# A change to a kernel

A Trainium2 kernel in raw Bass. Each change is traced through the code before it is run; then its result is given, and at the end why.

## The inputs

From the reference program:

~~~python
kernel_name = 'mk_xattn_seq_d2_seqx_r4_f3f353'
~~~

The reference program's inputs, by name, type and shape:

~~~text
x: float32 [8, 100, 512]
ctx_2048: float32 [8, 361, 512]
L0_xattn_w_q: float32 [512, 512]
L0_xattn_w_k: float32 [512, 512]
L0_xattn_w_v: float32 [512, 512]
L0_xattn_w_o: float32 [512, 512]
L0_xattn_alpha: float32 []
L1_xattn_ln1_scale: float32 [512]
L1_xattn_ln1_offset: float32 [512]
L1_xattn_wq1: float32 [512, 2048]
L1_xattn_bq1: float32 [2048]
L1_xattn_wk1: float32 [512, 2048]
L1_xattn_bk1: float32 [2048]
L1_xattn_wv1: float32 [512, 2048]
L1_xattn_bv1: float32 [2048]
L1_xattn_wo1: float32 [2048, 512]
L1_xattn_bo1: float32 [512]
L1_xattn_bias_k1: float32 [1, 1, 16, 128]
L1_xattn_bias_v1: float32 [1, 1, 16, 128]
L1_xattn_ln2_scale: float32 [512]
L1_xattn_ln2_offset: float32 [512]
L1_xattn_wq2: float32 [512, 2048]
L1_xattn_bq2: float32 [2048]
L1_xattn_wk2: float32 [512, 2048]
L1_xattn_bk2: float32 [2048]
L1_xattn_wv2: float32 [512, 2048]
L1_xattn_bv2: float32 [2048]
L1_xattn_wo2: float32 [2048, 512]
L1_xattn_bo2: float32 [512]
L1_xattn_bias_k2: float32 [1, 1, 16, 128]
L1_xattn_bias_v2: float32 [1, 1, 16, 128]
L1_xattn_ln_mlp_scale: float32 [512]
L1_xattn_ln_mlp_offset: float32 [512]
L1_xattn_w_fc1: float32 [512, 2048]
L1_xattn_b_fc1: float32 [2048]
L1_xattn_w_fc2: float32 [2048, 512]
L1_xattn_b_fc2: float32 [512]
~~~

## The kernel

This version passes the check below. Parts that the changes do not touch are left out, as marked.

~~~python
from contextlib import ExitStack
import numpy as np
import concourse.bass as bass
from concourse import mybir
F32 = mybir.dt.float32
F32R = mybir.dt.float32r
ACT = mybir.ActivationFunctionType
ALU = mybir.AluOpType
AX_X = mybir.AxisListType.X
P = 128
B, L, D = 8, 100, 512
S = 361
T = S + 1
H = 16
DC = D // P
HALVES = 2
NB = B // HALVES
N = NB * L
# ... lines 19 to 21 left out
LAYERS = 2
PAIRS = H // 2
STEPS = 2 * NB
# ... lines 25 to 28 left out
BQ, BK, BV, BIAS_K = range(4)
Y_BANKS = (0, 1, 0, 1, 0, 1, 2, 0)
WQ, WK, WV, WO = range(4)
SCALE_COL, OFFSET_COL, RES_COL = range(3)
def build(nc, xT_d, ctxT_d, ctx_d, l0w_d, alpha_d, pair_w_d, cols_d, rows_d, norm_d, mlp_w_d, mlp_b_d, out_d):
    with ExitStack() as ctx:
# ... lines 35 to 48 left out
        cols = sb("cols", [P, 4, LAYERS * H])
        bq_c, bk_c, bv_c = (sb(n, [P, 2]) for n in ("bq_c", "bk_c", "bv_c"))
        mlp_b = sb("mlp_b", [P, FB])
        mlp_b_c = sb("mlp_b_c", [P, 2])
        xT = sb("xT", [P, DC, N])
# ... lines 54 to 81 left out
        pT_hi, pT_lo = split("pT", [P, 3, 2, L])
# ... lines 83 to 85 left out
        vb_rows = sb("vb_rows", [1, 2, 2 * P])
        dv = sb("dv", [1, 2 * P])
        dv_hi, dv_lo = split("dvs", [1, 2 * P])
        psum = ctx.enter_context(nc.psum_tensor("psum", [P, 8, 512], F32))
        bank = [psum[:, j, :] for j in range(8)]
        K_BANK, S_BANK, PT_BANK, U_BANK, R_BANK = 0, 1, 2, 3, 5
        def sems(names):
            return [sem(n) for n in names.split()]
        const_ready, const0, x_ready = sems("const_ready const0 x_ready")
        x_ld, alpha_ld, cols_ld, ct_ld, cr_clear = sems("x_ld alpha_ld cols_ld ct_ld cr_clear")
        cr_ld = sem("cr_ld")
        l0w_ld = [sem(f"l0w_ld{j}") for j in range(4)]
# ... lines 98 to 104 stand in the diff
        wq_hi_s, wk_hi_s, wv_hi_s, wo_hi_s = sems("wq_hi_s wk_hi_s wv_hi_s wo_hi_s")
        wq_done, wk_done, wv_done, wo_done = sems("wq_done wk_done wv_done wo_done")
        vb_ld, dv_s, dv_hi_s, dv_lo_s = sems("vb_ld dv_s dv_hi_s dv_lo_s")
        bq_ready, bk_ready, bv_ready, kcol_hi, kcol_lo = sems("bq_ready bk_ready bv_ready kcol_hi kcol_lo")
        q_mm, q_hi_s, q_lo_s, k_mm, k_hi_s, k_lo_s = sems("q_mm q_hi_s q_lo_s k_mm k_hi_s k_lo_s")
        s_mm, s_max, s_neg, s_exp, s_rcp, s_norm = sems("s_mm s_max s_neg s_exp s_rcp s_norm")
        pt_mm, pt_hi_s, pt_lo_s, pb_s, u_mm, u_hi_s, u_lo_s = sems("pt_mm pt_hi_s pt_lo_s pb_s u_mm u_hi_s u_lo_s")
        o_mm, o_hi_s, o_lo_s, y_mm, y_add = sems("o_mm o_hi_s o_lo_s y_mm y_add")
        mstage_ld = [sem(f"mstage_ld{j}") for j in range(2)]
        mw_hi_s, w1_ready, w2_ready, mlp_b_ready = sems("mw_hi_s w1_ready w2_ready mlp_b_ready")
        g_mm, g_gelu, g_hi_s, g_lo_s, m_mm, m_add = sems("g_mm g_gelu g_hi_s g_lo_s m_mm m_add")
        landed = sem("landed")
        def wait(eng, s, base, local, first):
            if first and local <= 0:
                return
            eng.wait_ge(s, base + local)
        def chunk(ap, c):
# ... lines 122 to 127 stand in the diff
            body(0, True, False)
            with eng.Fori(1, PAIRS - 1) as pair:
                body(pair, False, False)
            body(PAIRS - 1, False, True)
        def x_is(half, blocks):
            return half * 4 + (blocks + 1)
        def steps_before(sb_, i, first):
            return (sb_, i, first) if i >= 0 else (sb_ - STEPS, i + STEPS, False)
        block = ctx.enter_context(nc.Block())
        @block.sync
        def _(sp):
            sp.dma_start(alpha_col[:, :], alpha_d.partition_broadcast(P)).then_inc(alpha_ld, 16)
            sp.dma_start(cols[:, :, :], cols_d).then_inc(cols_ld, 16)
            sp.dma_start(mlp_b[:, :], mlp_b_d).then_inc(landed, 16)
            with sp.Fori(0, HALVES) as half:
                sp.wait_ge(x_ready, x_is(half, 0))
                for b in range(NB):
                    if b >= 1:
                        sp.wait_ge(ct_lo_s, half * NB + b)
                    sp.dma_start(ct_stage[:, :, :], ctxT_d[bass.ds(half * NB + b, 1)].rearrange("o p c s -> (o p) c s"))\
                      .then_inc(ct_ld, 16)
                    if b >= 1:
                        sp.wait_ge(cr_lo_s, half * NB + b)
                    else:
                        sp.wait_ge(cr_clear, half + 1)
                    rows = ctx_d[bass.ds(half * NB + b, 1)].rearrange("o s d -> (o s) d")
                    sp.dma_start(cr_stage[1:CH, 0, :], rows[0:CH - 1, :]).then_inc(cr_ld, 16)
                    sp.dma_start(cr_stage[0:CH, 1, :], rows[CH - 1:2 * CH - 1, :]).then_inc(cr_ld, 16)
                    sp.dma_start(cr_stage[0:CH - 1, 2, :], rows[2 * CH - 1:S, :]).then_inc(cr_ld, 16)
                    if b == 0:
                        sp.wait_ge(landed, half * (16 * DC) + 16)
                        sp.dma_start(xT[:, :, :], xT_d[bass.ds(half, 1)].rearrange("o p c n -> (o p) c n")).then_inc(x_ld, 16)
                with sp.Fori(0, LAYERS) as l:
                    ph = half * LAYERS + l
                    sp.wait_ge(x_ready, half * 4 + l + 2)
                    sp.dma_start(norm_p[:, :, :], norm_d[bass.ds(l, 1)].rearrange("o p c k -> (o p) c k"))\
                      .then_inc(norm_ld, 16)
                    pg = ph * PAIRS
                    def load(slot, w, pair):
                        sp.dma_start(stage[slot][:, :, :],
                                     pair_w_d[bass.ds((l * PAIRS + pair) * 4 + w, 1)].rearrange("o p u n -> (o p) u n"))\
                          .then_inc(stage_ld[slot], 16)
                    def load_wo(pair):
                        sp.wait_ge(wv_done, (pg + pair) * 2 + 2)
                        load(0, WO, pair)
                        if not isinstance(pair, int) or pair > 0:
                            sp.wait_ge(dv_s, pg + pair)
                        sp.dma_start(vb_rows[:, :, :], rows_d[bass.ds(l * PAIRS + pair, 1)]).then_inc(vb_ld, 16)
                    load(1, WQ, 0)
                    sp.wait_ge(wq_done, pg * 2 + 2)
                    load(1, WK, 0)
                    def load_pair(pair, first, last):
                        if not first:
                            load_wo(pair - 1)
# ... lines 182 to 192 stand in the diff
                sp.dma_start(norm_p[:, :, :], norm_d[LAYERS]).then_inc(norm_ld, 16)
                def load_mlp(pair, first, last):
                    for u in range(2):
                        wait(sp, w2_ready, half * FB + pair * 2, u - 1, first)
                        sp.dma_start(stage[u][:, :, :],
                                     mlp_w_d[bass.ds(pair * 2 + u, 1)].rearrange("o p m n -> (o p) m n"))\
                          .then_inc(mstage_ld[u], 16)
                pairs(sp, load_mlp)
                for m in range(DC):
                    sp.wait_ge(m_add, half * FB * DC + (DC * (FB - 1) + m + 1))
                    sp.dma_start(out_d[bass.ds(half, 1), :, m, :].rearrange("o p n -> (o p) n"), xT[:, m, :])\
                      .then_inc(landed, 16)
            sp.wait_ge(landed, (HALVES * DC + 1) * 16)
        @block.gpsimd
        def _(pool):
            def copy(out, in_):
                return nc.gpsimd.tensor_tensor(out, in_, zero_col[0:in_.shape[0], :].broadcast_to(tuple(in_.shape)), ALU.add)
# ... lines 210 to 217 left out
            with pool.Fori(0, HALVES) as half:
# ... lines 219 to 224 left out
                with pool.Fori(0, LAYERS) as l:
                    ph = half * LAYERS + l
                    pool.wait_ge(x_ready, half * 4 + l + 2)
                    pg = ph * PAIRS
# ... lines 229 to 233 left out
                    def split_wq(pair, first):
                        pool.wait_ge(stage_ld[1], (pg + pair) * 32 + 16)
                        for u in range(2):
                            wait(pool, q_mm, (pg + pair) * 2, u - 1, first)
                            split_one(wq_hi[:, u, :], wq_lo[:, u, :], 1, u, wq_hi_s, wq_done, pair)
                    def split_wk(pair, first):
                        pool.wait_ge(stage_ld[1], (pg + pair) * 32 + 32)
                        for u in range(2):
                            wait(pool, k_mm, (pg + pair) * STEPS, u - 1, first)
                            split_one(wk_hi[:, u, :], wk_lo[:, u, :], 1, u, wk_hi_s, wk_done, pair)
                    def split_wv(pair, first):
                        pool.wait_ge(stage_ld[0], (pg + pair) * 32 + 16)
                        for u in range(2):
                            wait(pool, o_mm, (pg + pair) * 2, u - 1, first)
                            split_one(wv_hi[:, u, :], wv_lo[:, u, :], 0, u, wv_hi_s, wv_done, pair)
                    def split_wo(pair, u, first):
                        if u == 0:
                            pool.wait_ge(stage_ld[0], (pg + pair) * 32 + 32)
                        wait(pool, y_mm, (pg + pair) * 8, 4 * u, first)
                        split_one(wo_hi[:, :], wo_lo[:, :], 0, u, wo_hi_s, wo_done, pair)
                    def bias_rows(pair):
                        pool.wait_ge(vb_ld, (pg + pair) * 16 + 16)
                        nc.gpsimd.tensor_tensor(dv[:, :], vb_rows[:, 1, :], vb_rows[:, 0, :], ALU.subtract)\
                          .then_inc(dv_s, 1)
                        pool.wait_ge(dv_s, pg + pair + 1)
                        copy(dv_hi[:, :], dv[:, :]).then_inc(dv_hi_s, 1)
# ... lines 260 to 286 stand in the diff
                    for u in range(2):
                        pool.wait_ge(mstage_ld[u], half * (PAIRS * 16) + (pair * 16 + 16))
                        wait(pool, g_mm, fb, u - 1, first)
                        copy(wk_hi[:, u, :], stage[u][:, 0, :]).then_inc(mw_hi_s, 1)
                        pool.wait_ge(mw_hi_s, fb * 2 + (2 * u + 1))
                        nc.gpsimd.tensor_tensor(wk_lo[:, u, :], stage[u][:, 0, :], wk_hi[:, u, :].bitcast(F32),
                                                ALU.subtract).then_inc(w1_ready, 1)
                        if first and u == 0:
                            pool.wait_ge(n_lo, half * 6 + 6)
                        wait(pool, m_mm, fb * DC, (u - 1) * DC, first)
                        copy(w2_hi[:, u, :], stage[u][:, 1, :]).then_inc(mw_hi_s, 1)
                        pool.wait_ge(mw_hi_s, fb * 2 + (2 * u + 2))
# ... lines 299 to 302 left out
        def _(pe):
# ... lines 304 to 311 left out
            def single_head(half):
# ... lines 313 to 334 left out
                for b in range(NB):
# ... lines 336 to 338 left out
                    mm.then_inc(lp_mm, 1)
                    if b + 1 < NB:
                        scores0(b + 1)
                    pe.wait_ge(lp_lo, half * NB + (b + 1))
                    pe.wait_ge(cr_lo_s, half * NB + (b + 1))
                    if b >= 1:
                        pe.wait_ge(lu_lo, half * NB + b)
# ... lines 346 to 350 left out
                    mm.then_inc(lu_mm, 1)
                pe.wait_ge(lu_lo, half * NB + NB)
                for m in range(DC):
                    product(bank[m][:, 0:N], lambda c: chunk(vo_hi[:, c, :], m), lambda c: chunk(vo_lo[:, c, :], m),
                            lambda c: h_hi[:, c, :], lambda c: h_lo[:, c, :]).then_inc(ld_mm, 1)
            def norm_sums(k2):
                for n in range(2):
                    for c in range(DC):
                        mm = pe.matmul(bank[n][:, 0:NQ], mean_w[:, :], xT[:, c, piece(n)], start=(c == 0),
# ... lines 360 to 367 left out
            def layer(half, l):
                ph = half * LAYERS + l
# ... lines 370 to 372 left out
                def queries(pair2, u, r):
                    pe.wait_ge(wq_done, pair2 + (u + 1))
                    product(bank[R_BANK + r][:, 0:N], lambda c: chunk(wq_hi[:, u, :], c), lambda c: chunk(wq_lo[:, u, :], c),
                            lambda c: h_hi[:, c, :], lambda c: h_lo[:, c, :]).then_inc(q_mm, 1)
                def prob_rows(st, i, first):
                    pe.wait_ge(s_norm, st + (i + 1))
                    wait(pe, pt_lo_s, st, i, first)
                    for t, (t0, rows) in enumerate(CHUNKS):
                        mm = pe.transpose(bank[PT_BANK][0:rows, t * L:(t + 1) * L], prob[0:L, t0:t0 + rows],
                                          ident[0:L, 0:L])
                    mm.then_inc(pt_mm, 1)
                def attend(st, b, first):
                    pe.wait_ge(pt_lo_s, st + (2 * b + 2))
                    for m in range(DC):
                        if m % 2 == 0:
                            wait(pe, u_lo_s, st, 2 * b - 1 + m // 2, first)
                        out = bank[U_BANK + m // 2][:, (m % 2) * 2 * L:(m % 2 + 1) * 2 * L]
                        for t, (_, rows) in enumerate(CHUNKS):
                            mm = mm3(out, chunk(r_hi[0:rows, 3 * b + t, :], m), chunk(r_lo[0:rows, 3 * b + t, :], m),
                                     pT_hi[0:rows, t, :, :], pT_lo[0:rows, t, :, :], start=(t == 0), stop=(t == 2))
                        if m % 2 == 1:
                            mm.then_inc(u_mm, 1)
                def outputs(pg):
                    pe.wait_ge(u_lo_s, pg * STEPS)
                    pe.wait_ge(dv_lo_s, pg)
                    pe.wait_ge(pb_s, pg * NB)
                    for u in range(2):
                        pe.wait_ge(wv_done, pg * 2 - 1 + u)
                        out = bank[R_BANK + 1 + u][:, 0:N]
                        for c in range(DC):
                            mm3(out, chunk(wv_hi[:, u, :], c), chunk(wv_lo[:, u, :], c), u_hi[:, c, u, :], u_lo[:, c, u, :],
# ... lines 404 to 423 stand in the diff
                        if b == 0:
                            pe.wait_ge(wk_done, pg * 2 + (u + 1))
# ... lines 426 to 456 stand in the diff
                    if b == 0:
                        pe.wait_ge(kcol_lo, pg * 2 + (u + 1))
                        pe.wait_ge(q_lo_s, pg * 2 + (u + 1))
# ... lines 460 to 474 stand in the diff
                pe.wait_ge(n_lo, half * 6 + 6)
                def hidden(fb, u, first):
                    pe.wait_ge(w1_ready, fb + (u + 1))
                    wait(pe, g_gelu, fb, u - 1, first)
                    product(bank[u % 2][:, 0:N], lambda c: chunk(wk_hi[:, u % 2, :], c),
                            lambda c: chunk(wk_lo[:, u % 2, :], c), lambda c: h_hi[:, c, :], lambda c: h_lo[:, c, :])\
                        .then_inc(g_mm, 1)
                def mlp_steps(pair, first, last):
                    fb = half * FB + pair * 2
                    for u in range(2):
                        if not (last and u == 1):
# ... lines 486 to 488 left out
                        for m in range(DC):
                            wait(pe, m_add, fb * DC, (u - 1) * DC + m + 1, first)
# ... lines 491 to 494 left out
            with pe.Fori(0, HALVES) as half:
                pe.wait_ge(x_ready, x_is(half, 0))
                single_head(half)
                with pe.Fori(0, LAYERS) as l:
# ... lines 499 to 501 left out
        def _(act):
            def copy(out, in_):
                return nc.scalar.activation(out, in_, ACT.Copy)
            def single_head(half):
                for j in range(4):
                    act.dma_start(l0w[j][:, :, :], l0w_d[j]).then_inc(l0w_ld[j], 16)
                for b in range(NB):
# ... lines 509 to 512 left out
                    if b == 0:
                        act.wait_ge(x_ld, half * 16 + 16)
                        copy(h_hi[:, :, :], xT[:, :, :]).then_inc(x_hi_s, 1)
# ... lines 516 to 527 left out
                for b in range(NB):
                    act.wait_ge(lp_mm, half * NB + (b + 1))
                    copy(p0_hi[0:CH, :, :].rearrange("p t q -> p (t q)"), bank[6][0:CH, 0:3 * L]).then_inc(lp_hi, 1)
                    if b + 1 < NB:
                        exp0(b + 1)
                    act.wait_ge(lu_mm, half * NB + (b + 1))
                    copy(h_hi[:, :, batch(b)], bank[7][:, 0:DC * L].rearrange("p (m q) -> p m q", q=L)).then_inc(lu_hi, 1)
# ... lines 535 to 545 left out
            def layer(half, l):
                ph = half * LAYERS + l
                norm_act(half * 6 + l * 2)
                act.wait_ge(n_lo, half * 6 + l * 2 + 2)
                def exps(st, i, first):
                    act.wait_ge(s_neg, st + (i + 1))
                    wait(act, pt_mm, st, i, first)
# ... lines 553 to 555 left out
                def prob_hi(pg, i, first):
                    b, u = divmod(i, 2)
                    act.wait_ge(pt_mm, pg * STEPS + (i + 1))
                    if u == 0:
                        wait(act, pb_s, pg * NB, b, first)
                    copy(pT_hi[0:CH, :, u, :], bank[PT_BANK][0:CH, 0:3 * L].rearrange("p (t q) -> p t q", q=L))\
                        .then_inc(pt_hi_s, 1)
                def attended_hi(st, b):
                    for a in range(2):
                        act.wait_ge(u_mm, st + (2 * b + a + 1))
                        copy(u_hi[:, 2 * a:2 * a + 2, :, batch(b)],
                             bank[U_BANK + a][:, 0:4 * L].rearrange("p (m u q) -> p m u q", u=2, q=L)).then_inc(u_hi_s, 1)
                def outputs_hi(pg, u):
                    act.wait_ge(o_mm, pg * 2 - 1 + u)
                    if u == 0:
                        act.wait_ge(bv_ready, pg)
                    else:
                        act.wait_ge(y_mm, pg * 8 - 4)
                    nc.scalar.activation(o_hi[:, :], bank[R_BANK + 1 + u][:, 0:N], ACT.Identity,
                                         bias=bv_c[:, u:u + 1]).then_inc(o_hi_s, 1)
                def q_hi_of(pg, u, r):
                    act.wait_ge(q_mm, pg * 2 + (u + 1))
                    if u == 0:
                        act.wait_ge(bq_ready, pg + 1)
                    nc.scalar.activation(q_hi[:, u, :], bank[R_BANK + r][:, 0:N], ACT.Identity,
                                         bias=bq_c[:, u:u + 1]).then_inc(q_hi_s, 1)
                def pair_steps(pair, first, last):
                    pg = ph * PAIRS + pair
                    st = pg * STEPS
                    for i in range(STEPS):
                        u = i % 2
                        act.wait_ge(k_mm, st + (i + 1))
                        if i == 0:
                            act.wait_ge(bk_ready, pg + 1)
# ... lines 590 to 620 stand in the diff
                norm_act(half * 6 + 4)
                act.wait_ge(n_lo, half * 6 + 6)
                def mlp_act(pair, first, last):
                    fb = half * FB + pair * 2
                    for u in range(2):
                        act.wait_ge(g_mm, fb + (u + 1))
                        act.wait_ge(mlp_b_ready, fb + (u + 1))
                        wait(act, g_lo_s, fb, u - 1, first)
                        nc.scalar.activation(gelu[:, u, :], bank[u][:, 0:N], ACT.Gelu, bias=mlp_b_c[:, u:u + 1])\
                          .then_inc(g_gelu, 1)
                        act.wait_ge(g_gelu, fb + (u + 1))
                        wait(act, m_mm, fb * DC, DC * (u - 1), first)
# ... lines 633 to 635 left out
            with act.Fori(0, HALVES) as half:
                act.wait_ge(x_ready, x_is(half, 0))
                single_head(half)
                with act.Fori(0, LAYERS) as l:
# ... lines 640 to 642 left out
        def _(dve):
# ... lines 644 to 646 left out
            def low_biased(out, value, bias, hi):
                return nc.vector.scalar_tensor_tensor(out=out, in0=value, scalar=bias, in1=hi.bitcast(F32), op0=ALU.add,
# ... lines 649 to 651 left out
            def maxima(st, scores, scale, mm, max_s, neg_s, count):
# ... lines 653 to 655 left out
                nc.vector.tensor_scalar(st[:, 1:2], st[:, 0:1], -scale, None, ALU.mult).then_inc(neg_s, 1)
            def normalise(st, p, exp_s, rcp_s, norm_s, count):
# ... lines 658 to 660 left out
                nc.vector.tensor_scalar(p, p, st[:, 3:4], None, ALU.mult).then_inc(norm_s, 1)
            def single_head(half):
                nc.vector.memset(cr_stage[:, :, :], 0.0).then_inc(cr_clear, 1)
                nc.vector.memset(prob0[:, 0:1], 0.0)
                for b in range(NB):
# ... lines 666 to 668 left out
                    if b == 0:
                        dve.wait_ge(x_hi_s, half + 1)
                        low(h_lo[:, :, :], xT[:, :, :], h_hi[:, :, :]).then_inc(x_lo_s, 1)
# ... lines 672 to 681 left out
                    maxima(st, bank[4 + b % 2][0:L, 1:T], FULL_SCALE, ls_mm, ls_max, ls_neg, count)
                    normalise(st, prob0[0:L, 1:T], ls_exp, ls_rcp, ls_norm, count)
                softmax0(0)
                for b in range(NB):
                    dve.wait_ge(lp_hi, half * NB + (b + 1))
                    low(p0_lo[0:CH, :, :].rearrange("p t q -> p (t q)"), bank[6][0:CH, 0:3 * L],
                        p0_hi[0:CH, :, :].rearrange("p t q -> p (t q)")).then_inc(lp_lo, 1)
                    if b + 1 < NB:
                        softmax0(b + 1)
                    dve.wait_ge(lu_hi, half * NB + (b + 1))
                    low(h_lo[:, :, batch(b)], bank[7][:, 0:DC * L].rearrange("p (m q) -> p m q", q=L),
                        h_hi[:, :, batch(b)]).then_inc(lu_lo, 1)
# ... lines 694 to 701 stand in the diff
                    dve.wait_ge(n_mean, k2 + n + 1)
                    mean = bank[n][:, 0:NQ].unsqueeze(1).broadcast_to((P, DC, NQ))
                    nc.vector.tensor_tensor(cen[:, n, :, :], xT[:, :, piece(n)], mean, sub).then_inc(n_cen, 1)
                dve.wait_ge(norm_ld, norms * 16 + 16)
                dve.wait_ge(n_cen, k2 + 2)
                for c in range(DC):
                    r = nc.vector.tensor_scalar(xT[:, c, :], xT[:, c, :], norm_p[:, c, RES_COL:RES_COL + 1], None,
                                                ALU.add)
                r.then_inc(n_res, 1)
                for n in range(2):
                    dve.wait_ge(n_sd, k2 + n + 1)
                    nc.vector.reciprocal(rstd[:, n, :], rstd[:, n, :]).then_inc(n_rstd, 1)
                    dve.wait_ge(n_rstd, k2 + n + 1)
                    r = rstd[:, n, :].unsqueeze(1).broadcast_to((P, DC, NQ))
                    nc.vector.tensor_tensor(cen[:, n, :, :], cen[:, n, :, :], r, ALU.mult).then_inc(n_scaled, 1)
                    dve.wait_ge(n_scaled, k2 + n + 1)
                    for c in range(DC):
                        f = nc.vector.tensor_scalar(cen[:, n, c, :], cen[:, n, c, :],
                                                    norm_p[:, c, SCALE_COL:SCALE_COL + 1],
                                                    norm_p[:, c, OFFSET_COL:OFFSET_COL + 1], ALU.mult, ALU.add)
# ... lines 722 to 725 left out
            def layer(half, l):
                ph = half * LAYERS + l
                norm_dve(half * 6 + l * 2, half * 3 + l)
                def column(out, kind, pair, ready, n=2, u=0):
                    src = cols[:, kind, bass.ds(l * H + (pair * 2 + u), n)]
                    return nc.vector.tensor_scalar(out, src, 0.0, None, ALU.add).then_inc(ready, 1)
                def queries_lo(pg, u, r):
                    dve.wait_ge(q_hi_s, pg * 2 + (u + 1))
                    low_biased(q_lo[:, u, :], bank[R_BANK + r][:, 0:N], bq_c[:, u:u + 1], q_hi[:, u, :]).then_inc(q_lo_s, 1)
                def softmax(st, i):
                    maxima(stats[0:L, i % 2, :], bank[S_BANK][0:L, 0:T], HEAD_SCALE, s_mm, s_max, s_neg, st + (i + 1))
                    normalise(stats[0:L, i % 2, :], prob[0:L, :], s_exp, s_rcp, s_norm, st + (i + 1))
                def prob_lo(pg, i):
                    b, u = divmod(i, 2)
                    dve.wait_ge(pt_hi_s, pg * STEPS + (i + 1))
                    low(pT_lo[0:CH, :, u, :], bank[PT_BANK][0:CH, 0:3 * L].rearrange("p (t q) -> p t q", q=L),
                        pT_hi[0:CH, :, u, :]).then_inc(pt_lo_s, 1)
                    if u == 1:
                        dve.wait_ge(pt_lo_s, pg * STEPS + (i + 1))
                        nc.vector.tensor_copy(pb_hi[0:1, :, batch(b)], pT_hi[0:1, 0, :, :].bitcast(F32))
                        nc.vector.tensor_copy(pb_lo[0:1, :, batch(b)], pT_lo[0:1, 0, :, :].bitcast(F32)).then_inc(pb_s, 1)
                def attended_lo(st, b):
                    for a in range(2):
                        dve.wait_ge(u_hi_s, st + (2 * b + a + 1))
                        low(u_lo[:, 2 * a:2 * a + 2, :, batch(b)],
                            bank[U_BANK + a][:, 0:4 * L].rearrange("p (m u q) -> p m u q", u=2, q=L),
                            u_hi[:, 2 * a:2 * a + 2, :, batch(b)]).then_inc(u_lo_s, 1)
                def outputs_lo(pg, u):
                    dve.wait_ge(o_hi_s, pg * 2 - 1 + u)
                    low_biased(o_lo[:, :], bank[R_BANK + 1 + u][:, 0:N], bv_c[:, u:u + 1], o_hi[:, :]).then_inc(o_lo_s, 1)
                def add_pieces(pg, u):
                    for m in range(DC):
                        y = u * DC + m
                        dve.wait_ge(y_mm, pg * 8 + (y - 7))
                        nc.vector.tensor_tensor(xT[:, m, :], bank[R_BANK + Y_BANKS[y]][:, 0:N], xT[:, m, :], ALU.add)\
                          .then_inc(y_add, 1)
                def pair_steps(pair, first, last):
                    pg = ph * PAIRS + pair
                    st = pg * STEPS
                    for i in range(STEPS):
                        u = i % 2
                        dve.wait_ge(k_hi_s, st + (i + 1))
                        low_biased(k_lo[:, u, 1:T], bank[K_BANK][:, 1:T], bk_c[:, u:u + 1], k_hi[:, u, 1:T])\
                            .then_inc(k_lo_s, 1)
                        if i < 2:
                            column(k_hi[:, u, 0:1], BIAS_K, pair, kcol_hi, 1, u)
                            dve.wait_ge(kcol_hi, pg * 2 + (u + 1))
                            low(k_lo[:, u, 0:1], cols[:, BIAS_K, bass.ds(l * H + (pair * 2 + u), 1)], k_hi[:, u, 0:1])\
                                .then_inc(kcol_lo, 1)
# ... lines 775 to 825 stand in the diff
                def bias(f, u):
                    nc.vector.tensor_scalar(mlp_b_c[:, u:u + 1], mlp_b[:, bass.ds(f, 1)], 0.0, None, ALU.add)\
                      .then_inc(mlp_b_ready, 1)
                def gate_lo(fb, u):
                    dve.wait_ge(g_hi_s, fb + (u + 1))
                    low(g_lo[:, u % 2, :], gelu[:, u % 2, :], g_hi[:, u % 2, :]).then_inc(g_lo_s, 1)
                def mlp_dve(pair, first, last):
                    fb = half * FB + pair * 2
                    for u in range(2):
                        if not last:
                            bias(pair * 2 + (u + 2), u)
                        if not (last and u == 1):
                            gate_lo(fb, u + 1)
                        for m in range(DC):
                            dve.wait_ge(m_mm, fb * DC + (u * DC + m + 1))
                            nc.vector.tensor_tensor(xT[:, m, :], bank[2 + m][:, 0:N], xT[:, m, :], ALU.add)\
# ... lines 842 to 854 left out
            with dve.Fori(0, HALVES) as half:
                single_head(half)
                with dve.Fori(0, LAYERS) as l:
                    layer(half, l)
                mlp_block(half)
def kernel(**inputs):
# ... lines 861 to 866 left out
    def head_cols(m):
        return rows(np.moveaxis(m.reshape(D, H, P), 1, 0)).reshape(H, P, D)
    def both(name):
        return np.stack([a[f"L1_xattn_{name}1"], a[f"L1_xattn_{name}2"]])
    def layer_w(i):
        w = {n: a[f"L1_xattn_{n}{i}"] for n in ("wq", "wk", "wv", "wo")}
        m = np.stack([head_cols(w["wq"]), head_cols(w["wk"]), head_cols(w["wv"]), w["wo"].reshape(H, P, D)])
        return m.reshape(4, PAIRS, 2, P, D).transpose(1, 0, 3, 2, 4)
    def norm_cols(*names):
        return np.stack([a[f"L1_xattn_{n}"].reshape(DC, P).T for n in names], 2)
    arrays = {
        "xT": rows(a["x"].reshape(HALVES, N, D).transpose(0, 2, 1)),
# ... lines 879 to 883 left out
        "pair_w": np.concatenate([layer_w(1), layer_w(2)]).reshape(LAYERS * PAIRS * 4, P, 2, D),
        "cols": np.stack([both(n).reshape(LAYERS * H, P).T for n in ("bq", "bk", "bv", "bias_k")], 1),
        "v_rows": np.stack([both("bv").reshape(LAYERS * PAIRS, 2 * P), both("bias_v").reshape(LAYERS * PAIRS, 2 * P)], 1),
# ... lines 887 to 900 left out
~~~

## The check

Each version is built for the chip and then run in the instruction-level simulator with its race detector on. The run must end, and the outputs must be finite and agree with the reference within bounds. A version can fail by a data race, a semaphore race, a deadlock, NaN or inf, wrong values, a read of memory that it has not written, or a refusal by the build. The simulator fills memory that was never written with NaN and refuses most reads of bytes that still belong to an earlier tile.

## Change 1, to the kernel above

~~~diff
--- before.py
+++ after.py
@@ -98,7 +98,7 @@
         x_hi_s, x_lo_s, ct_hi_s, ct_lo_s, cr_hi_s, cr_lo_s = sems("x_hi_s x_lo_s ct_hi_s ct_lo_s cr_hi_s cr_lo_s")
         lw_mm, lw_hi, lw_lo, lq_mm, lq_hi, lq_lo = sems("lw_mm lw_hi lw_lo lq_mm lq_hi lq_lo")
         ls_mm, ls_max, ls_neg, ls_exp, ls_rcp, ls_norm = sems("ls_mm ls_max ls_neg ls_exp ls_rcp ls_norm")
-        lp_mm, lp_hi, lp_lo, lu_mm, lu_hi, lu_lo, ld_mm, ld_add = sems("lp_mm lp_hi lp_lo lu_mm lu_hi lu_lo ld_mm ld_add")
+        lp_mm, lp_hi, lp_lo, lu_mm, lu_hi, lu_lo, ld_mm = sems("lp_mm lp_hi lp_lo lu_mm lu_hi lu_lo ld_mm")
         norm_ld, n_mean, n_cen, n_sq, n_var, n_sd, n_rstd, n_scaled, n_full, n_hi, n_lo, n_res = sems(
             "norm_ld n_mean n_cen n_sq n_var n_sd n_rstd n_scaled n_full n_hi n_lo n_res")
         stage_ld = [sem(f"stage_ld{j}") for j in range(2)]
@@ -122,6 +122,8 @@
             return ap[:, c * P:(c + 1) * P]
         def piece(n):
             return slice(n * NQ, (n + 1) * NQ)
+        def added(half, l):
+            return half * (DC + LAYERS * PAIRS * 8) + l * (PAIRS * 8) + DC
         def batch(b):
             return slice(b * L, (b + 1) * L)
         def pairs(eng, body):
@@ -182,11 +184,11 @@
                         if not last:
                             sp.wait_ge(wk_done, (pg + pair) * 2 + 2)
                             load(1, WQ, pair + 1)
-                        wait(sp, wo_done, (pg + pair) * 2, 0, first)
-                        load(0, WV, pair)
                         if not last:
                             sp.wait_ge(wq_done, (pg + pair) * 2 + 4)
                             load(1, WK, pair + 1)
+                        wait(sp, wo_done, (pg + pair) * 2, 0, first)
+                        load(0, WV, pair)
                     pairs(sp, load_pair)
                     load_wo(PAIRS - 1)
                 sp.wait_ge(x_ready, x_is(half, 3))
@@ -260,27 +262,27 @@
                         pool.wait_ge(dv_hi_s, pg + pair + 1)
                         nc.gpsimd.tensor_tensor(dv_lo[:, :], dv[:, :], dv_hi[:, :].bitcast(F32), ALU.subtract)\
                           .then_inc(dv_lo_s, 1)
-                    def values_side(pair, first):
-                        split_wo(pair, 0, first)
-                        bias_rows(pair)
-                        split_wo(pair, 1, False)
+                    def split_pair(pair, first, last):
+                        if not first:
+                            split_wo(pair - 1, 0, isinstance(pair, int) and pair == 1)
+                            bias_rows(pair - 1)
+                        if not last:
+                            split_wq(pair + 1, False)
+                        if not first:
+                            split_wo(pair - 1, 1, False)
+                        if not last:
+                            split_wk(pair + 1, False)
+                        split_wv(pair, first)
                     split_wq(0, True)
                     split_wk(0, True)
-                    split_wq(1, False)
-                    split_wv(0, True)
-                    split_wk(1, False)
-                    values_side(0, True)
-                    split_wq(2, False)
-                    split_wv(1, False)
-                    split_wk(2, False)
+                    split_pair(0, True, False)
+                    split_pair(1, False, False)
                     with pool.Fori(2, PAIRS - 1) as pair:
-                        values_side(pair - 1, False)
-                        split_wq(pair + 1, False)
-                        split_wv(pair, False)
-                        split_wk(pair + 1, False)
-                    values_side(PAIRS - 2, False)
-                    split_wv(PAIRS - 1, False)
-                    values_side(PAIRS - 1, False)
+                        split_pair(pair, False, False)
+                    split_pair(PAIRS - 1, False, True)
+                    split_wo(PAIRS - 1, 0, False)
+                    bias_rows(PAIRS - 1)
+                    split_wo(PAIRS - 1, 1, False)
                 pool.wait_ge(x_ready, x_is(half, 3))
                 def split_mlp(pair, first, last):
                     fb = half * FB + pair * 2
@@ -404,20 +406,20 @@
                                 start=(c == 0), stop=False)
                         mm3(out, dv_hi[0:1, u * P:(u + 1) * P], dv_lo[0:1, u * P:(u + 1) * P], pb_hi[0:1, u, :],
                             pb_lo[0:1, u, :], start=False, stop=True).then_inc(o_mm, 1)
-                def project(pg, u):
+                def project(pg, ya, u):
                     pe.wait_ge(o_lo_s, pg * 2 - 1 + u)
                     pe.wait_ge(wo_done, pg * 2 - 1 + u)
                     for m in range(DC):
                         y = u * DC + m
                         before = {2: 0, 3: 1, 4: 2, 5: 3, 7: 4}.get(y)
                         if before is not None:
-                            pe.wait_ge(y_add, pg * 8 + (before - 7))
+                            pe.wait_ge(y_add, ya + (before + 1))
                         mm3(bank[R_BANK + Y_BANKS[y]][:, 0:N], chunk(wo_hi, m), chunk(wo_lo, m), o_hi[:, :], o_lo[:, :])\
                             .then_inc(y_mm, 1)
                 def pair_steps(pair, first, last):
                     pg = ph * PAIRS + pair
                     st = pg * STEPS
-                    before = None if first else pg - 1
+                    ya = added(half, l) + (pair - 1) * 8
                     for i in range(STEPS):
                         b, u = divmod(i, 2)
                         ctx_b = slice(b * T, (b + 1) * T)
@@ -426,31 +428,29 @@
                         wait(pe, k_lo_s, st, i, first)
                         product(bank[K_BANK][:, 0:T], lambda c: chunk(wk_hi[:, u, :], c), lambda c: chunk(wk_lo[:, u, :], c),
                                 lambda c: c_hi[:, c, ctx_b], lambda c: c_lo[:, c, ctx_b]).then_inc(k_mm, 1)
+                        if i == 0:
+                            if not first:
+                                attend((pg - 1) * STEPS, 2, False)
+                                pe.wait_ge(y_add, ya)
+                            queries(pg * 2, 0, 1)
+                        if i == 1:
+                            queries(pg * 2, 1, 0)
+                        if i == 2 and not first:
+                            attend((pg - 1) * STEPS, 3, False)
+                        if i == 3 and not first:
+                            outputs(pg)
+                        if i == 4 or i == 6:
+                            attend(st, i // 2 - 2, first)
+                        if i == 5 and not first:
+                            project(pg, ya, 0)
+                        if i == 7 and not first:
+                            project(pg, ya, 1)
+                        if not first or i >= 2:
+                            prob_rows(*steps_before(st, i - 2, first))
                         if i >= 1:
                             scores_at(pg, i - 1, first)
                         elif not first:
-                            scores_at(before, STEPS - 1, False)
-                        if i % 2 == 1:
-                            if i >= 3:
-                                attend(st, (i - 3) // 2, first)
-                            elif not first:
-                                attend(before * STEPS, NB - 1, False)
-                        if i == 0:
-                            queries(pg * 2, 1, 0)
-                        if i == 2 and not first:
-                            outputs(pg)
-                        if i == 4 and not first:
-                            project(pg, 0)
-                        if i == 6 and not first:
-                            project(pg, 1)
-                        if i == 7 and not last:
-                            if not first:
-                                pe.wait_ge(y_add, pg * 8)
-                            queries(pg * 2 + 2, 0, 1)
-                        if i >= 1:
-                            prob_rows(st, i - 1, first)
-                        elif not first:
-                            prob_rows(before * STEPS, STEPS - 1, False)
+                            scores_at(pg - 1, STEPS - 1, False)
                 def scores_at(pg, i, first):
                     b, u = divmod(i, 2)
                     pe.wait_ge(k_lo_s, pg * STEPS + (i + 1))
@@ -460,15 +460,18 @@
                     wait(pe, s_exp, pg * STEPS, i, first)
                     mm3(bank[S_BANK][0:L, 0:T], q_hi[:, u, batch(b)], q_lo[:, u, batch(b)],
                         k_hi[:, u, :], k_lo[:, u, :]).then_inc(s_mm, 1)
-                queries(ph * H, 0, 1)
                 pairs(pe, pair_steps)
                 end = ph * PAIRS + (PAIRS - 1)
+                ya = added(half, l) + (PAIRS - 1) * 8
+                prob_rows(end * STEPS, STEPS - 2, False)
                 scores_at(end, STEPS - 1, False)
+                attend(end * STEPS, 2, False)
                 prob_rows(end * STEPS, STEPS - 1, False)
-                attend(end * STEPS, NB - 1, False)
+                attend(end * STEPS, 3, False)
+                pe.wait_ge(y_add, ya)
                 outputs(end + 1)
-                project(end + 1, 0)
-                project(end + 1, 1)
+                project(end + 1, ya, 0)
+                project(end + 1, ya, 1)
             def mlp_block(half):
                 pe.wait_ge(x_ready, x_is(half, 3))
                 norm_sums(half * 6 + 4)
@@ -590,31 +593,33 @@
                         wait(act, s_mm, st, i - 1, first)
                         nc.scalar.activation(k_hi[:, u, 1:T], bank[K_BANK][:, 1:T], ACT.Identity,
                                              bias=bk_c[:, u:u + 1]).then_inc(k_hi_s, 1)
+                        if i == 0:
+                            if not first:
+                                attended_hi((pg - 1) * STEPS, 2)
+                            q_hi_of(pg, 0, 1)
+                        if i == 1:
+                            q_hi_of(pg, 1, 0)
+                        if i == 2 and not first:
+                            attended_hi((pg - 1) * STEPS, 3)
+                        if i == 3 and not first:
+                            outputs_hi(pg, 0)
+                        if i == 4 or i == 6:
+                            attended_hi(st, i // 2 - 2)
+                        if i == 5 and not first:
+                            outputs_hi(pg, 1)
+                        if i >= 2:
+                            prob_hi(pg, i - 2, first)
+                        elif not first:
+                            prob_hi(pg - 1, STEPS + i - 2, False)
                         if not first or i >= 1:
                             exps(*steps_before(st, i - 1, first))
-                        if i % 2 == 1:
-                            if i >= 3:
-                                attended_hi(st, (i - 3) // 2)
-                            elif not first:
-                                attended_hi((pg - 1) * STEPS, NB - 1)
-                        if i == 0:
-                            q_hi_of(pg, 1, 0)
-                        if i == 2 and not first:
-                            outputs_hi(pg, 0)
-                        if i == 4 and not first:
-                            outputs_hi(pg, 1)
-                        if i == 7 and not last:
-                            q_hi_of(pg + 1, 0, 1)
-                        if i >= 1:
-                            prob_hi(pg, i - 1, first)
-                        elif not first:
-                            prob_hi(pg - 1, STEPS - 1, False)
-                q_hi_of(ph * PAIRS, 0, 1)
                 pairs(act, pair_steps)
                 end = ph * PAIRS + (PAIRS - 1)
+                prob_hi(end, STEPS - 2, False)
                 exps(end * STEPS, STEPS - 1, False)
+                attended_hi(end * STEPS, 2)
                 prob_hi(end, STEPS - 1, False)
-                attended_hi(end * STEPS, NB - 1)
+                attended_hi(end * STEPS, 3)
                 outputs_hi(end + 1, 0)
                 outputs_hi(end + 1, 1)
             def mlp_block(half):
@@ -694,8 +699,8 @@
                 for m in range(DC):
                     dve.wait_ge(ld_mm, half * DC + (m + 1))
                     nc.vector.scalar_tensor_tensor(out=xT[:, m, :], in0=bank[m][:, 0:N], scalar=alpha_col[:, 0:1],
-                                                   in1=xT[:, m, :], op0=ALU.mult, op1=ALU.add).then_inc(ld_add, 1)
-                dve.wait_ge(ld_add, half * DC + DC)
+                                                   in1=xT[:, m, :], op0=ALU.mult, op1=ALU.add).then_inc(y_add, 1)
+                dve.wait_ge(y_add, added(half, 0))
                 block_done()
             def norm_dve(k2, norms):
                 for n in range(2):
@@ -775,51 +780,55 @@
                         if i == 7 and not last:
                             dve.wait_ge(k_lo_s, st + STEPS)
                             column(bk_c[:, :], BK, pair + 1, bk_ready)
-                        softmax(*((st, i - 1) if i >= 1 else ((pg - 1) * STEPS, STEPS - 1))) if i >= 1 or not first else None
-                        if i % 2 == 1:
-                            if i >= 3:
-                                attended_lo(st, (i - 3) // 2)
-                            elif not first:
-                                attended_lo((pg - 1) * STEPS, NB - 1)
                         if i == 0:
+                            if not first:
+                                attended_lo((pg - 1) * STEPS, 2)
+                            dve.wait_ge(bq_ready, pg + 1)
+                            queries_lo(pg, 0, 1)
+                        if i == 1:
                             queries_lo(pg, 1, 0)
-                        if i == 1:
+                        if i == 2:
                             if not last:
                                 dve.wait_ge(q_lo_s, pg * 2 + 2)
                                 column(bq_c[:, :], BQ, pair + 1, bq_ready)
                             if not first:
                                 column(bv_c[:, :], BV, pair - 1, bv_ready)
-                        if i == 2 and not first:
+                                attended_lo((pg - 1) * STEPS, 3)
+                        if i == 3 and not first:
                             dve.wait_ge(bv_ready, pg)
                             outputs_lo(pg, 0)
-                        if i == 4 and not first:
+                        if i == 4 or i == 6:
+                            attended_lo(st, i // 2 - 2)
+                        if i == 5 and not first:
                             add_pieces(pg, 0)
                             outputs_lo(pg, 1)
-                        if i == 6 and not first:
+                        if i == 7 and not first:
                             add_pieces(pg, 1)
-                        if i == 7 and not last:
-                            dve.wait_ge(bq_ready, pg + 2)
-                            queries_lo(pg + 1, 0, 1)
+                        if i >= 2:
+                            prob_lo(pg, i - 2)
+                        elif not first:
+                            prob_lo(pg - 1, STEPS + i - 2)
                         if i >= 1:
-                            prob_lo(pg, i - 1)
+                            softmax(st, i - 1)
                         elif not first:
-                            prob_lo(pg - 1, STEPS - 1)
+                            softmax((pg - 1) * STEPS, STEPS - 1)
                 column(bq_c[:, :], BQ, 0, bq_ready)
                 column(bk_c[:, :], BK, 0, bk_ready)
                 dve.wait_ge(bk_ready, ph * PAIRS + 1)
-                queries_lo(ph * PAIRS, 0, 1)
                 pairs(dve, pair_steps)
                 end = ph * PAIRS + (PAIRS - 1)
+                prob_lo(end, STEPS - 2)
                 softmax(end * STEPS, STEPS - 1)
+                column(bv_c[:, :], BV, PAIRS - 1, bv_ready)
+                attended_lo(end * STEPS, 2)
                 prob_lo(end, STEPS - 1)
-                column(bv_c[:, :], BV, PAIRS - 1, bv_ready)
-                attended_lo(end * STEPS, NB - 1)
+                attended_lo(end * STEPS, 3)
                 dve.wait_ge(bv_ready, end + 1)
                 outputs_lo(end + 1, 0)
                 add_pieces(end + 1, 0)
                 outputs_lo(end + 1, 1)
                 add_pieces(end + 1, 1)
-                dve.wait_ge(y_add, end * 8 + 8)
+                dve.wait_ge(y_add, added(half, l) + PAIRS * 8)
                 block_done()
             def mlp_block(half):
                 norm_dve(half * 6 + 4, half * 3 + 2)
~~~

### Trace

1. The hunks in order.
   - `ld_add` is removed; `added(half, l)` is new.
   - SP: the WV load into `stage[0]` moves after the WK load into `stage[1]`.
   - Pool: `split_pair` reorders wq, wo, bias, wk and wv splits.
   - PE `project`: the `y_add` waits use `ya`.
   - PE `pair_steps`: transposes move to lag i-2; attends move to i = 4, 6 and next 0, 2; queries to 0 and 1; outputs to 3; project to 5 and 7.
   - PE tail: two prob_rows and two attends. `queries(ph * H, 0, 1)` before the loop goes.
   - ACT and DVE: the matching loop and tail changes.
   - DVE: the single-head add increments `y_add`, and the layer-end wait uses `added`.

2. Do the `y_add` numbers agree? One half adds 4 (single head) plus 2*8*8 = 128, so 132, as `half * (DC + LAYERS * PAIRS * 8)` says. For half 0, layer 0, `added` is 4 and the layer ends at 68, which is `added(0, 1)`. At pair 1, `ya` = 4 and at pair 7, 52. Piece y=2 (bank 5) waits ya+1, its bank's y0; y=3 waits ya+2; y=4 ya+3; y=5 ya+4; y=7 ya+5, the y4 add. Each names the bank's last user. Closed.

3. Can SP and Pool block each other? Pair 0: SP waits wk_done 2, loads WQ1, waits wq_done 4, loads WK1, then WV0. Pool runs wq1, wk1 (k_mm 7 and 8), wv0 in that order. Pair 1: SP loads WO0 after wv_done 2, WQ2 after wk_done 4, WK2 after wq_done 6, WV1 after wo_done 2. Pool runs wo(0,0), bias(0), wq2, wo(0,1) at y_mm 4, wk2 at k_mm 15 and 16, wv1. PE reaches y_mm 4 at i=5 and needs wo(0,1) only at i=7. Last trip: wo(6,·), wv7, then wo(7,0), bias, wo(7,1), matching SP's final `load_wo`. The `stage_ld` counts 16 and 32 keep their order in both slots. No cycle.

4. Bank 6 and bank 5 for queries: at i=0 PE waits `y_add, ya`, so y5 and y7 of the previous project are drained. At i=3 `outputs` writes banks 6 and 7; `scores_at(pg, 0)` at i=1 and `scores_at(pg, 1)` at i=2 waited q_lo_s pg*2+1 and pg*2+2. Closed by those waits. `bq_c` is rewritten only after q_lo_s pg*2+2.

5. Is `pb_hi` overwritten while `outputs` still reads it at i=3? DVE `prob_lo(pg, 1)` at i=3 writes `pb_hi[0:1, :, batch(0)]`, and waits pt_hi_s st+2. ACT gives that after pt_mm st+2, from `prob_rows` step 1, which PE issues after `outputs(pg)`. The Trainium skill's TensorE page states that matmuls start and complete in program order, so the reads are over. `u_hi` batch 0 is likewise written only after u_mm of the attend at i=4.

6. Steady loop, lag 2: prob_rows(i-2) waits s_norm of softmax(i-2), done in DVE iteration i-1, and pt_lo_s of prob_lo(i-3), also iteration i-1. exps(i-1) waits pt_mm for step i-2, issued before scores(i-1). Progress holds.

7. `pT` has one place per u: `split("pT", [P, 3, 2, L])`. `attend(st, b)` reads `pT_hi[0:rows, t, :, :]`, that is steps 2b and 2b+1. Step 2b+2 overwrites u=0. What holds the overwrite back? `prob_hi` waits only pt_mm of its own step, plus `pb_s` for u=0; neither follows the attend. The protection is ACT's program order: `attended_hi` waits u_mm, then comes `prob_hi`.
   - i=4: attended_hi(0), then prob_hi(2). Held.
   - i=6: attended_hi(1), then prob_hi(4). Held.
   - next pair, i=0: attended_hi(2), then prob_hi(6). Held.
   - next pair, i=2: attended_hi(3), then prob_hi(0). Held.

8. Now the tail, where pair 7 has no next pair. ACT runs `prob_hi(end, STEPS - 2, False)`, then `exps(end * STEPS, STEPS - 1, False)`, then `attended_hi(end * STEPS, 2)`. The order is reversed against i=0 of the loop. PE also runs `prob_rows(end * STEPS, STEPS - 2, False)`, then `scores_at(end, STEPS - 1, False)`, then `attend(end * STEPS, 2, False)`.
   With half 0, layer 0, end=7 and st=56:
   - PE transposes step 6 into bank 2 and raises pt_mm to 63.
   - ACT's prob_hi(7, 6) waits pt_mm 63 and pb_s 7*4+3 = 31. pb_s 31 comes from prob_lo(5) in DVE's i=7. Both are met.
   - ACT writes `pT_hi[0:CH, :, 0, :]` with step 6.
   - PE meanwhile does scores_at step 7 (k_lo_s 64, s_exp 63, both from i=7 work) and then attend 2, whose wait is pt_lo_s 56+6 = 62, met by prob_lo(5).
   - attend 2 reads `pT_hi[..., 0, :]`, expecting step 4.

9. Is there any edge between that read and that write? PE's u_lo_s waits for attend 2 (56+3 and 56+4) concern attended_lo(1), done at i=6. The s_exp 63 wait follows exps(6), which ACT issues before the tail prob_hi. Nothing makes ACT wait for u_mm 56+5 or 56+6 before its write, and nothing makes PE wait for pt_hi_s 63. The read and the write are unordered in both directions.

10. The same holds for the low half: DVE tail `prob_lo(end, STEPS - 2)` waits only pt_hi_s 63 and writes `pT_lo[0:CH, :, 0, :]`, which attend 2 also reads. `attended_lo(end * STEPS, 2)` comes later. Step 7 is safe: ACT's second prob_hi follows attended_hi(2).

11. Remaining tail: attend 3 waits pt_lo_s 64, outputs waits u_lo_s 64, and project uses ya=60 and reaches 68. No hang there, so the tail runs on past the conflict.

12. Ranking: the deadlock, bank and counter suspicions closed. The `pT_hi` and `pT_lo` conflict in each layer's tail is open on every schedule as a missing order, and wrong numbers could follow since attend 2 may mix step 6 into batch 2. The race detector should report the unordered accesses before any value comparison.

Verdict before the run: it fails with a data race (chance of passing: 4 in 100).

### Result

The version failed with a data race.

~~~text
RaceCondition: Single-core race (core 0)
WRITE(pT_hi) without proper synchronization with prior op READ(pT_hi) which is PE instruction #3159, but this WRITE is only synchronized with PE instructions through #3144.
Prior Instruction I-2739 :  PE Matmult out=[dt.float32@psum_set+1736:[[4096, 128], [1, 200]]] in=[dt.float32r@pT_hi_set:[[600, 121], [1, 200]], dt.float32r@ctx_rows_lo_set+3200:[[6144, 121], [1, 128]]] start_tensor_calc=False stop_tensor_calc=False tile_size=(128, 128) tile_position=(0, 0) 
Current Instruction I-3763 : ACT Activation wait:S[pb_s]>=R[Activation_tmp_3760] out=[dt.float32r@pT_hi_set:[[600, 121], [200, 3], [1, 100]]] in=[dt.float32@psum_set+1024:[[4096, 121], [1, 300]], 0, 1, 0] func=ActivationFunctionType.Copy  update:S[pt_hi_s]++1
~~~

## Trying a fix

Steps 8 to 10 found this: READ #3159 is `attend` 2 (`ctx_rows_lo_set+3200` is row block 6, m=1); I-3763, with its `pb_s` wait, is the tail's `prob_hi`, synchronized only through #3144. `attended_hi` 2 and `attended_lo` 2 must precede the step-6 copies, as in the loop at i=0.

~~~diff
--- before.py
+++ after.py
@@ -616,7 +616,7 @@
                 pairs(act, pair_steps)
                 end = ph * PAIRS + (PAIRS - 1)
+                attended_hi(end * STEPS, 2)
                 prob_hi(end, STEPS - 2, False)
                 exps(end * STEPS, STEPS - 1, False)
-                attended_hi(end * STEPS, 2)
                 prob_hi(end, STEPS - 1, False)
                 attended_hi(end * STEPS, 3)
@@ -818,8 +818,8 @@
                 pairs(dve, pair_steps)
                 end = ph * PAIRS + (PAIRS - 1)
+                attended_lo(end * STEPS, 2)
                 prob_lo(end, STEPS - 2)
                 softmax(end * STEPS, STEPS - 1)
                 column(bv_c[:, :], BV, PAIRS - 1, bv_ready)
-                attended_lo(end * STEPS, 2)
                 prob_lo(end, STEPS - 1)
                 attended_lo(end * STEPS, 3)
~~~

The `u_mm` wait now precedes the step-6 write of `pT_hi`, and the `u_hi_s` wait precedes that of `pT_lo`. The new risk is a deadlock, but PE reaches `attend` 2 with `k_lo_s` 64, `s_exp` 63, `pt_lo_s` 62 and `u_lo_s` 60, all given by loop work, before it needs tail softmax 7. No count changes. A second fault hidden behind the first, or in left-out lines, remains possible but looks unlikely. Chance of passing: 91 in 100.

The patched version passed the check.

The pass bears out the `pT_hi` cause. The `pT_lo` half had no report, and neither hunk was run alone. By the code, `attended_lo` 2 need not precede the step-6 copy, as the try said it must: the tail's `prob_lo` of step 6 waits for `pt_hi_s` 63, which the patched ACT gives only after its `u_mm` waits for `attend` 2. The ACT hunk alone therefore orders both writes, and the DVE hunk only brings the tail into line with the loop. The patch cures the fault by order on ACT and DVE, and was not run on a chip. It gives up the overlap of PE's tail `attend` 2 with ACT's step-6 copy and `exps` 7. Issuing that attend before `prob_rows` of step 6 on PE would also order the read first. That the write was the tail's is inferred from the loop's order.

## Why change 1 failed

The deciding rule is the Trainium skill's overview page: engines run in parallel and synchronise only through semaphores. A chip could therefore mix step 6 into batch 2 (not run).

In the original kernel the same `prob_hi` waits sufficed, because each attend and its `attended_hi` came before the overwriting step's transposes and `prob_hi`.

The trace in hindsight. The trace's forecast was right, and by the right cause. Steps 8 and 9 decided it; their 63, 31, 62, 59 and 60 recount correctly.

Step 7 is false in "neither follows the attend", and "The protection is ACT's program order" names only one of two protections. In the loop PE issues `attend` before `prob_rows(*steps_before(st, i - 2, first))`, at i=4 for step 2 and likewise at i=6 and the next 0 and 2. So `pt_mm` does follow the attend there, and it protects as well as `attended_hi` does. In the patched version's tail PE still issues the step-6 transposes before attend 2, so there the protection of `pT_hi` comes from ACT's order alone, and `pt_hi_s` carries it to DVE.

The second conflict, `pT_lo` in step 10, was not reported; the patched version orders it too. That version's pass also supports steps 2 to 6 and 11 in the simulator.

To carry over. When a software-pipelined loop gains a step of lag, compare the hand-written tail with the loop body on every engine: for each single-place buffer, the overwriting write must still be ordered after the last consumer has finished, for instance by a wait for that consumer or for something that is itself ordered after its completion, or, where both are on one engine, by an explicit drain.
